# A change to a kernel

A Trainium2 kernel in raw Bass. Each change is traced through the code before it is run; then its result is given, and at the end why.

## The inputs

The reference program's inputs, by name, type and shape:

~~~text
x: float32 [1250, 1024]
src: int32 [40000]
dst: int32 [40000]
L0_gnn_rms_w: float32 [1024]
L0_gnn_W_down: float32 [1024, 256]
L0_gnn_Wl: float32 [256, 256]
L0_gnn_Wr: float32 [256, 256]
L0_gnn_att: float32 [4, 64]
L0_gnn_W_up: float32 [256, 1024]
L0_mix_Wq: float32 [1024, 1024]
L0_mix_bq: float32 [1024]
L0_mix_Wk: float32 [1024, 1024]
L0_mix_bk: float32 [1024]
L0_mix_Wv: float32 [1024, 1024]
L0_mix_bv: float32 [1024]
L0_mix_Wo: float32 [1024, 1024]
L0_mix_bo: float32 [1024]
L0_ffn_gate_w: float32 [512, 1024]
L0_ffn_up_w: float32 [512, 1024]
L0_ffn_down_w: float32 [1024, 512]
L0_ffn_s_in: float32 [1]
L0_ffn_s_in_down: float32 [1]
~~~

## The kernel

This version passes the check below. Parts that the changes do not touch are left out, as marked.

~~~python
import math
from contextlib import ExitStack
import concourse.bass as bass
from concourse import mybir
ALU = mybir.AluOpType
ACT = mybir.ActivationFunctionType
AX = mybir.AxisListType
F32 = mybir.dt.float32
BF16 = mybir.dt.bfloat16
I32 = mybir.dt.int32
U8 = mybir.dt.uint8
P = 128
N = 1250
E = 40000
D = 1024
HID = 256
H = 4
DH = HID // H
MR = DH + 1
HR = DH + 2
SLOPE = 0.2
ROW = H * HR
I = 512
C = 10
NC = 128
NP = NC * C
LAST_ROWS = N - NC * (C - 1)
# ... lines 28 to 36 stand in the diff
PIECES = 4
TP = TC // PIECES
FAR = 1.0e30
# ... lines 40 to 42 left out
QB = 16
SCALE = (D // 16) ** -0.5
EXPONENT = 0x7F800000
TIE_UP = 1.0 + 2.0 ** -22
# ... lines 47 to 57 stand in the diff
        g += [("hid", 2 * n, "act"), ("hid", 2 * n + 1, "act")]
    g += [("lr", c, "act") for c in range(C)] + [("lin", 0, "act")]
    for kind, eng in (("gram", "act"), ("p", "dve"), ("kv", "dve"), ("t1", "act"), ("t2", "act")):
# ... lines 61 to 65 left out
def gps_layer(nc, x, src, dst, rms_w, w_down, wl, wr, att, w_up, wq, bq, wk_t, bk, wv_t, bv,
# ... lines 67 to 70 left out
    count = {"act": 0, "dve": 0}
    for _, _, e in groups:
        count[e] += 1
        taken.append(count[e])
    with ExitStack() as ctx:
        def sb(name, shape, dt=F32):
            return ctx.enter_context(nc.sbuf_tensor(name, shape, dt))
        def ps(name, shape, dt=F32):
            return ctx.enter_context(nc.psum_tensor(name, shape, dt))
        def sem(name):
# ... lines 81 to 87 stand in the diff
        xhat = big_b[0:NC, :].rearrange("p (c d) -> p c d", c=C)
# ... lines 89 to 98 left out
        xr_sb = sb("xr_sb", [NC, C, H * MR])
        round_mem = sb("round_mem", [P, 4 * (R + 1) * ROW + SLOTS * H + R * HID])
        xg = [round_mem[0:NC, i * (R + 1) * ROW:(i + 1) * (R + 1) * ROW].rearrange("p (j f) -> p j f", j=R + 1)
              for i in range(4)]
        m0 = 4 * (R + 1) * ROW
        beside = round_mem[0:NC, m0:m0 + SLOTS * H].rearrange("p (j h) -> p j h", h=H)
        msum = round_mem[0:NC, m0 + SLOTS * H:m0 + SLOTS * H + R * HID]
        xg_mem = round_mem[:, 0:4752]
        m_mem = round_mem[:, 4752:7872]
        prod_mem = round_mem[:, 7872:]
        acc_sb = sb("acc_sb", [NC, C, ROW])
        z = sb("z", [NC, 3, R + 1, H])
        pz = sb("pz", [NC, 2, R + 1, H])
        idx = sb("idx", [NC, C, SLOTS], I32)
        unused = sb("unused", [NC, C, SLOTS], U8)
        att_sb = sb("att_sb", [P, H, DH])
# ... lines 115 to 124 stand in the diff
        rrms = sb("rrms", [NC, C])
# ... lines 126 to 139 left out
        top_first = sb("top_first", [NC, C, H])
        tick = sb("tick", [P, 2])
        flags = sb("flags", [P, 2])
# ... lines 143 to 145 left out
        tp = ps("tp", [P, 2, HALF])
# ... lines 147 to 149 left out
        edges_in = sem("edges_in")
# ... lines 151 to 156 stand in the diff
        bo_in = sem("bo_in")
# ... lines 158 to 162 left out
        xg_in = [sem(f"xg_in{i}") for i in range(4)]
        pool_const = sem("pool_const")
# ... lines 165 to 172 left out
        tot_done, off_done, csr_done = sem("tot_done"), sem("off_done"), sem("csr_done")
# ... lines 174 to 178 left out
        over_edge, over_near, over_idx, over_xg, over_z, over_e, over_dve = (
            sem(f"over_{k}") for k in ("edge", "near", "idx", "xg", "z", "e", "dve"))
        start_done, idx_done = sem("start_done"), sem("idx_done")
        acc_full = sem("acc_full")
        acc_taken = {"act": sem("acc_taken_act"), "dve": sem("acc_taken_dve")}
# ... lines 184 to 191 left out
        lin_done, rescaled = sem("lin_done"), sem("rescaled")
        z_done, e_done, mul_done, sum_done = sem("z_done"), sem("e_done"), sem("mul_done"), sem("sum_done")
        gnn_norm = sem("gnn_norm")
# ... lines 195 to 203 left out
        base = xhat
# ... lines 205 to 220 left out
        blocks_of = tail_mem[0:NC, 7 * I + 2 * NP:7 * I + 2 * NP + 8 * NB].rearrange("p (a b) -> p a b", a=8)
# ... lines 222 to 227 stand in the diff
        wt = xg_mem[:, behind:behind + D]
        wq_bf = [xg_mem[:, behind + D + i * I:behind + D + (i + 1) * I].bitcast(BF16) for i in range(2)]
# ... lines 230 to 239 left out
        hist = m_mem[0:DG_HI, 1440:1472]
        hist_inc = m_mem[0:DG_HI, 1472:1504]
        hist_exc = m_mem[0:DG_HI, 1504:1536]
# ... lines 243 to 248 stand in the diff
        node_row = xg_mem[0:EP, 0:N]
        place_of = xg_mem[0:EP, N:2 * N]
# ... lines 251 to 255 left out
        before = m_mem[0:EP, 1600:1600 + EP]
# ... lines 257 to 260 left out
        next_edge, left = over[:, 0:C], over[:, 10:10 + C]
# ... lines 262 to 281 left out
        read_by = {3 + 2 * i + h: index_of[kind, 7 + 8 * h] + 1
# ... lines 283 to 288 stand in the diff
        @block.sync
        def _(sp):
# ... lines 291 to 293 left out
                sp.dma_start(dst_next[EP - 1:EP, :], dst[E - 1:E].rearrange("(p t) -> p t", t=1)).then_inc(edges_in, 16)
# ... lines 295 to 301 stand in the diff
            sp.dma_start(wlr_sb[:, :, HID:2 * HID], wr.rearrange("(k p) d -> p k d", p=P)).then_inc(gnn_w_in, 16)
            with nc.allow_non_contiguous_dma(reason="columns of small vectors"):
                for v, to in ((rms_w, rms_col), (bv, bv_col), (bq, bq_col)):
                    sp.dma_start(to[:], v.rearrange("(k p) -> p k", p=P)).then_inc(consts_in, 16)
            sp.dma_start(att_sb[:, :, 0:DH], att.unsqueeze(0).to_broadcast([P, H, DH])).then_inc(consts_in, 16)
            sp.dma_start(s_in_bc[:, 0:1], s_in.rearrange("(a b) -> a b", a=1).to_broadcast([P, 1])).then_inc(consts_in, 16)
            sp.dma_start(s_in_bc[:, 1:2], s_in_down.rearrange("(a b) -> a b", a=1).to_broadcast([P, 1])).then_inc(consts_in, 16)
# ... lines 309 to 311 left out
            for q in range(12):
                if q == 1:
# ... lines 314 to 325 stand in the diff
                if q == 8:
# ... lines 327 to 349 left out
            sp.dma_start(wgu_sb, gu_dram).then_inc(tail_w_in, 16)
# ... lines 351 to 356 stand in the diff
                sp.dma_start(x_tile[c % 2][0:n, :], x[c * NC:c * NC + n, :]).then_inc(tail_x_in[c % 2], 16)
            for c in range(C):
                sp.wait_ge(y_done, c + 1)
                n = rows(c)
                sp.dma_start(out[c * NC:c * NC + n, :], base[0:n, c, :]).then_inc(stored, 16)
            sp.wait_ge(stored, 16 * C)
        @block.gpsimd
        def _(pool):
            steps = [0]
            def step(ins):
                steps[0] += 1
                ins.then_inc(pool_step, 1)
                pool.wait_ge(pool_step, steps[0])
# ... lines 370 to 383 left out
            step(nc.gpsimd.affine_select(out=ident[:], in_=ident[:], compare_op=ALU.not_equal, fill=1.0,
                                         base=0, pattern=[[-1, P]], channel_multiplier=1))
            nc.gpsimd.tensor_copy(identb[:], ident[:]).then_inc(pool_const, 1)
            step(nc.gpsimd.memset(tri[:], 1.0))
            nc.gpsimd.affine_select(out=tri[:], in_=tri[:], compare_op=ALU.is_gt, fill=0.0, base=0,
                                    pattern=[[1, DG_HI]], channel_multiplier=-1).then_inc(pool_const, 1)
            nc.gpsimd.iota(iota_i, pattern=[[1, 64]], base=0, channel_multiplier=0).then_inc(pool_const, 1)
            nc.gpsimd.iota(node_i, pattern=[[NC, C]], base=0, channel_multiplier=1).then_inc(pool_const, 1)
            nc.gpsimd.memset(minus_half[:], -0.5).then_inc(pool_const, 1)
# ... lines 393 to 404 stand in the diff
            pool.wait_ge(gnn_w_in, 48)
            nc.gpsimd.tensor_tensor(wd_sb, wd_sb, rms_col[:].unsqueeze(2).to_broadcast([P, KB, HID]),
# ... lines 407 to 410 left out
            nc.gpsimd.partition_all_reduce(flags_all[:, 0:1], flags[:, 0:1], P, bass.bass_isa.ReduceOp.max).then_inc(flag_all, 1)
            largest_weight(0)
            enter_piece(0)
# ... lines 414 to 419 stand in the diff
            nc.gpsimd.partition_all_reduce(flags_all[:, 1:2], flags[:, 1:2], P, bass.bass_isa.ReduceOp.max).then_inc(flag_all, 1)
            pool.wait_ge(order_done, 1)
            unordered = pool.value_load(flags_i[0:1, 0:1], min_val=0, max_val=1)
            with pool.If(unordered > 0):
                pool.wait_ge(sort_count, 1)
                nc.gpsimd.iota(is_node.bitcast(I32), pattern=[[1, N]], base=0, channel_multiplier=0).then_inc(sort_const, 1)
# ... lines 426 to 441 left out
            for n in (1, 2):
                largest_weight(n)
                enter_piece(4 * n)
                for q in range(4 * n, 4 * n + 4):
                    if q < 4 * n + 3:
# ... lines 447 to 453 stand in the diff
            pool.wait_ge(table_out, 16)
            rounds_over = pool.value_load(flags_i[0:1, 1:2], min_val=0, max_val=E)
            with pool.If(rounds_over > 0):
                pool.wait_ge(wq_tp, 12)
                with pool.Fori(0, rounds_over) as r:
                    for c in range(C):
# ... lines 460 to 466 left out
                        for j in range(R):
                            pool.indirect_dma_start(xg[0][:, j, :], None, msg_table,
                                                    bass.IndirectOffsetOnAxis(idx_over[:, j:j + 1], 0)).then_inc(over_xg, 16)
                pool.wait_ge(over_done, 1)
            def add_x(c):
                if c < C:
                    if c == 0:
                        pool.wait_ge(acc_taken["act"], count["act"])
# ... lines 475 to 519 stand in the diff
                    invert_deviation(c)
# ... lines 521 to 534 left out
        def _(pe):
# ... lines 536 to 578 left out
            def turn_weights(first, last):
                for q in range(first, last):
# ... lines 581 to 583 left out
                    for k in range(KB):
                        mm = nc.tensor.transpose(tpb[:, q % 2, k * P:(k + 1) * P], wq_bf[q % 2][:, k * P:(k + 1) * P], identb[:])
                    mm.then_inc(wq_tp, 1)
            turn_weights(0, 1)
# ... lines 588 to 594 stand in the diff
                group("lr", c, [(lambda a: a[0:NC, :], hid_t[:, k, c * NC:(c + 1) * NC], wlr_sb[:, k, :],
# ... lines 596 to 656 left out
            pe.wait_ge(acc_taken["dve"], taken[index_of["bias", 1]])
            for i in range(2 * C):
                c, h = divmod(i, 2)
                cols = slice(h * HALF, (h + 1) * HALF)
                group("base", i, [(lambda a: a[0:NC, :], xhat_t[:, k, c * NC:(c + 1) * NC], mat_a[:, k, cols], k == 0, False)
                                  for k in range(KB)] + [(lambda a: a[0:NC, :], ones_row[:, 0:NC], bias_row[:, cols], False, True)])
# ... lines 663 to 674 stand in the diff
                    pe.wait_ge(x2_done, c)
                else:
                    pe.wait_ge(acc_taken["act"], count["act"])
                pe.wait_ge(gt_taken, c + 1)
                for h in range(2):
                    for k in range(2):
                        mm = nc.tensor.matmul(acc[0:NC, h, :], gnn_tr[:, k, c * NC:(c + 1) * NC],
# ... lines 682 to 699 left out
            def down(c):
# ... lines 701 to 711 left out
                for h in range(2):
                    for k in range(4):
                        mm = nc.tensor.matmul(tp[0:NC, h, :], h_t[c % 2][:, k, 0:NC], wdn_sb[:, k, h * HALF:(h + 1) * HALF],
# ... lines 715 to 720 stand in the diff
                if 0 <= k < C:
                    gate_up(k)
                if 0 <= k - 1 < C:
# ... lines 724 to 731 stand in the diff
            at = max(at, freed.get(n - 4, 0))
            if i == 0 and kind in ("p", "kv", "t1", "t2", "base"):
# ... lines 734 to 738 left out
            round_of[n] = max(0, math.ceil((at - ROUND_0_AT) / ROUND_STEP))
# ... lines 740 to 748 stand in the diff
                act.wait_ge(rstd2_done, c + 1)
                if c >= 2:
                    act.wait_ge(q_done, c - 1)
                nc.scalar.activation(ln2[c % 2], base[:, c, :], ACT.Identity, scale=rstd[:, c:c + 1],
                                     bias=less_mean[:, c:c + 1]).then_inc(ln2_done, 1)
            def take_attention(c):
                act.wait_ge(gt_tp, c + 1)
                nc.scalar.copy(gnn_tr[:, :, c * NC:(c + 1) * NC],
                               tp[:, c % 2, 0:2 * NC].rearrange("p (k n) -> p k n", k=2)).then_inc(gt_taken, 1)
# ... lines 758 to 766 left out
            def take(n):
                kind, i, _ = groups[n]
# ... lines 769 to 772 left out
                if kind == "hid":
                    nn, mm = divmod(i, 2)
                    nc.scalar.copy(hid_t[:, mm, nn * NH2:(nn + 1) * NH2], a[:, 0:NH2]).then_inc(t, 1)
# ... lines 776 to 782 stand in the diff
                                         a[0:NC, HID:2 * HID].rearrange("p (h d) -> p h d", d=DH), ACT.Copy,
                                         scale=rrms[:, i:i + 1]).then_inc(t, 1)
                elif kind == "lin":
                    for c in range(C):
                        b = 2 * H * c
                        nc.scalar.activation(acc_sb[:, c, DH:ROW:HR], a[0:NC, b:b + H], ACT.Copy, scale=rrms[:, c:c + 1])
                        ins = nc.scalar.activation(xr_sb[:, c, DH:H * MR:MR], a[0:NC, b + H:b + 2 * H], ACT.Copy,
                                                   scale=rrms[:, c:c + 1])
# ... lines 791 to 829 left out
            with act.If(rounds_over > 0):
                with act.Fori(0, rounds_over) as r:
                    for c in range(C):
# ... lines 833 to 863 stand in the diff
                if 0 <= c < C:
# ... lines 865 to 867 left out
                    nc.scalar.activation(silu[c % 2], acc[0:NC, 2, :], ACT.Silu, scale=cscale[0:NC, 0:1]).then_inc(silu_done, 1)
# ... lines 869 to 881 left out
        def _(dve):
            steps = [0]
            def step(ins):
                steps[0] += 1
                ins.then_inc(dve_step, 1)
                dve.wait_ge(dve_step, steps[0])
# ... lines 888 to 911 left out
            def block_max(to, v):
# ... lines 913 to 918 stand in the diff
# ... lines 919 to 921 left out
            for c in range(C):
                nc.vector.tensor_scalar(xhat[:, c, :], xhat[:, c, :], mean_var[:, c, 0:1], rstd[:, c:c + 1],
                                        ALU.subtract, ALU.mult).then_inc(xhat_done, 1)
# ... lines 925 to 935 stand in the diff
            step(nc.vector.tensor_tensor(step_down[:, TC - 1:TC], dst_next, dst_i[:, TC - 1:TC], ALU.subtract))
            step(nc.vector.tensor_reduce(flags[0:EP, 0:1], step_down, AX.X, ALU.min))
            nc.vector.tensor_scalar(flags[0:EP, 0:1], flags[0:EP, 0:1], 0.0, None, ALU.is_lt).then_inc(flag_in, 1)
# ... lines 939 to 996 left out
            step(nc.vector.tensor_copy(hist, hist_ps))
            step(nc.vector.tensor_tensor_scan(hist_inc, ones32, hist, 0.0, ALU.mult, ALU.add))
# ... lines 999 to 1017 stand in the diff
            nc.vector.tensor_copy(flags_i[:, 1:2], over_f).then_inc(order_done, 1)
            dve.wait_ge(order_done, 2)
            unordered = dve.value_load(flags_i[0:1, 0:1], min_val=0, max_val=1)
            with dve.If(unordered > 0):
                dve.wait_ge(wq_tp, 4)
                dve.nop().then_inc(sort_count, 1)
# ... lines 1024 to 1056 left out
            for n in (1, 2):
# ... lines 1058 to 1060 left out
                for q in range(4 * n, 4 * n + 4):
                    if q < 4 * n + 3:
# ... lines 1063 to 1070 stand in the diff
                        step(nc.vector.tensor_tensor(t_idx, t_idx, lt_idx, ALU.mult))
                        step(nc.vector.tensor_tensor(unused[:], slot_b, deg_b, ALU.is_gt))
                        nc.vector.tensor_tensor(idx[:], t_idx, node_b, ALU.add).then_inc(idx_done, 1)
                    piece_rounded(q)
                weight_end(n)
            for k in range(KB):
                ins = nc.vector.tensor_reduce(colsum[:, k:k + 1], xhat_t[:, k, :], AX.X, ALU.add)
            ins.then_inc(colsum_done, 1)
            def take(n):
                kind, i, _ = groups[n]
                dve.wait_ge(acc_full, n + 1)
                a = acc[:, n % 4, :]
                t = acc_taken["dve"]
                h, m = divmod(i, 8)
                cols = slice(h * HALF, (h + 1) * HALF)
                if kind == "p0":
                    nc.vector.scalar_tensor_tensor(p0_sb[:], bv_col[:], float(N), a[:, 0:KB], ALU.mult, ALU.add).then_inc(t, 1)
                elif kind == "p":
                    dve.wait_ge(vb_in, 32)
                    nc.vector.scalar_tensor_tensor(mat_b[:, m, cols], bv_bc[:, cols], colsum[:, m:m + 1], a,
                                                   ALU.mult, ALU.add).then_inc(t, 1)
                elif kind == "kv":
                    nc.vector.scalar_tensor_tensor(mat_a[:, m, cols], bk_bc[:, cols], p0_sb[:, m:m + 1], a,
                                                   ALU.mult, ALU.add).then_inc(t, 1)
                elif kind == "bias":
                    dve.wait_ge(bo_in, 16)
                    cols = slice(i * HALF, (i + 1) * HALF)
                    nc.vector.scalar_tensor_tensor(bias_row[:, cols], a[0:1, :], SCALE, bias_row[:, cols],
                                                   ALU.mult, ALU.add).then_inc(t, 1)
            m4 = msum.rearrange("p (j h d) -> p j h d", j=R, d=DH)
# ... lines 1101 to 1117 stand in the diff
                    step(nc.vector.tensor_scalar(den, heads[:, :, MR], 1e-16, None, ALU.add))
                    step(nc.vector.reciprocal(den, den))
                    nc.vector.tensor_tensor(gnn_out[c].rearrange("p (h d) -> p h d", d=DH), heads[:, :, 0:DH],
                                            den.unsqueeze(2).to_broadcast([NC, H, DH]), ALU.mult).then_inc(gnn_norm, 1)
# ... lines 1122 to 1124 left out
            with dve.If(rounds_over > 0):
                seq = [0]
                def link(ins, r):
                    seq[0] += 1
# ... lines 1129 to 1136 stand in the diff
                    for c in range(C):
                        node = node_f[:, c:c + 1]
                        nc.vector.tensor_scalar(edge_i, next_edge[:, c:c + 1], float(E), None, ALU.min).then_inc(over_edge, 1)
# ... lines 1140 to 1170 left out
            def residual(c):
                dve.wait_ge(x2_full, c + 1)
                dve.wait_ge(base_done, c + 1)
                nc.vector.tensor_tensor(base[:, c, :].rearrange("p (a b) -> p a b", a=2), acc[0:NC, 0:2, :],
                                        base[:, c, :].rearrange("p (a b) -> p a b", a=2), ALU.add).then_inc(x2_done, 1)
                dve.wait_ge(x2_done, c + 1)
                nc.vector.bn_stats(stats[:, 0, :], base[:, c, 0:HALF])
                step(nc.vector.bn_stats(stats[:, 1, :], base[:, c, HALF:D]))
                step(nc.vector.bn_aggr(mean_var[:, c, :], stats[:].rearrange("p a b -> p (a b)")))
                nc.vector.tensor_scalar(less_mean[:, c:c + 1], mean_var[:, c, 0:1], -1.0, None, ALU.mult)
                nc.vector.tensor_scalar(small[:, c:c + 1], mean_var[:, c, 1:2], LN_EPS, None, ALU.add).then_inc(stats2_done, 1)
            def tail_scales(k):
                lo, hi = 0 if k + 1 < C else D // QB, NB if k - 1 >= 0 else D // QB
                if k == -1:
                    nc.vector.tensor_copy(tail_g[:, 0:D // QB], s_in_bc[0:NC, 0:1].to_broadcast([NC, D // QB]))
                    step(nc.vector.tensor_copy(tail_g[:, D // QB:], s_in_bc[0:NC, 1:2].to_broadcast([NC, I // QB])))
                if k - 1 >= 0:
                    c = k - 1
                    dve.wait_ge(silu_done, c + 1)
                    nc.vector.scalar_tensor_tensor(hidden, acc[0:NC, 3, :], cscale[0:NC, 1:2], silu[c % 2], ALU.mult, ALU.mult).then_inc(hid_done, 1)
                    dve.wait_ge(hid_done, c + 1)
                    ins = block_max(tail_max[:, D // QB:], hidden)
                if k + 1 < C:
                    dve.wait_ge(ln2_done, k + 2)
                    ins = block_max(tail_max[:, 0:D // QB], ln2[(k + 1) % 2])
                step(ins)
                if k >= 1:
                    dve.wait_ge(q_done, k)
                if k >= 3:
                    dve.wait_ge(h_done, k - 2)
                sc8, inv = tail_factors[k % 2]
                scales(tail_max[:, lo:hi], tail_g[:, lo:hi], (sc8[:, lo:hi], inv[:, lo:hi]),
                       (blocks_of[:, 2, lo:hi], blocks_of[:, 3, lo:hi])).then_inc(tail_scaled, 1)
# ... lines 1204 to 1213 left out
            def finish(c):
                dve.wait_ge(down_full, c + 1)
# ... lines 1216 to 1251 stand in the diff
                if k <= C:
                    tail_scales(k)
# ... lines 1254 to 1280 left out
~~~

## The check

Each version is built for the chip and then run in the instruction-level simulator with its race detector on. The run must end, and the outputs must be finite and agree with the reference within bounds. A version can fail by a data race, a semaphore race, a deadlock, NaN or inf, wrong values, a read of memory that it has not written, or a refusal by the build. The simulator fills memory that was never written with NaN and refuses most reads of bytes that still belong to an earlier tile. The race detector takes semaphore waits and drains, with what follows from them, as order. Queue order serves between TensorE's matmuls and transposes, except in the row-tile case below; on another engine it does not order a compute instruction's write after an earlier compute instruction's read, whatever the distance. It also counts as data races, when nothing orders them, two engines on one PSUM bank and 32-partition quadrant, reads included; two matmuls from different row tiles of one tiling mode into one bank and quadrant; and two Pool instructions in which different Q7 cores both read or both write the same 16 partitions, the cores being counted from each operand's start partition. A wait on an engine's compute instruction covers its earlier compute instructions. Most reads of SBUF or PSUM bytes last written under another tensor's name are refused, padding included.

## Change 1, to the kernel above

~~~diff
--- before.py
+++ after.py
@@ -28,9 +28,9 @@
 EP = 125
 KB = D // P
 R = 6
-RPC = 9
-SLOTS = R * RPC
-LAST = C * RPC - 1
+CAPS = (54, 41, 38, 36, 34, 33, 32, 30, 28, 26)
+SLOTS = max(CAPS)
+DEG_MAX, KEY_STEP = 1023.0, 2048.0
 PAD = 64
 DG_HI, DG_LO = 40, 32
 TC = E // EP
@@ -47,11 +47,22 @@
 HALF = 512
 NH2 = NP // 5
 GRAM_AT, GROUP_STEP = 115.0, {"gram": 9.0, "p0": 28.0, "base": 7.7}
-ROUND_0_AT, ROUND_STEP = 204.0, 8.2
+ROUND_0_AT, ROUND_STEP = 260.0, 9.4
 GRAM = ([(m, 1) for m in range(4)] + [(m, 0) for m in range(4)] + [(m, 1) for m in range(4, 8)]
         + [(m, 0) for m in range(4, 8)])
 def rows(c):
     return NC if c < C - 1 else LAST_ROWS
+def rounds():
+    out = []
+    for c, cap in enumerate(CAPS):
+        turns = -(-cap // R)
+        cuts = [cap * i // turns for i in range(turns + 1)]
+        out += [(c, cuts[r], cuts[r + 1] - cuts[r], r == 0, r == turns - 1) for r in range(turns)]
+    return out
+ROUNDS = rounds()
+LAST = len(ROUNDS) - 1
+LAST_OF = [g for g, (_, _, _, _, last) in enumerate(ROUNDS) if last]
+GATHERED = [sum(ROUNDS[i][2] for i in range(g % 4, g + 1, 4)) for g in range(LAST + 1)]
 def product_groups():
     g = []
     for n in range(5):
@@ -81,7 +92,10 @@
             return ctx.enter_context(nc.semaphore(name))
         msg_table = nc.dram_tensor("msg_table", (NP, ROW), F32, kind="Internal").ap()
         src_table = nc.dram_tensor("src_table", (1, E + PAD), I32, kind="Internal").ap()
-        csr_dram = nc.dram_tensor("csr_dram", (2, DG_HI * DG_LO), F32, kind="Internal").ap()
+        csr_dram = nc.dram_tensor("csr_dram", (3, DG_HI * DG_LO), F32, kind="Internal").ap()
+        perm_dram = nc.dram_tensor("perm_dram", (NP, 3), F32, kind="Internal").ap()
+        xr_table = nc.dram_tensor("xr_table", (NP, H * MR), F32, kind="Internal").ap()
+        gnn_dram = nc.dram_tensor("gnn_dram", (NP, HID), F32, kind="Internal").ap()
         gu_dram = nc.dram_tensor("gu_dram", (P, KB, D), BF16, kind="Internal").ap()
         dn_dram = nc.dram_tensor("dn_dram", (P, 4, D), BF16, kind="Internal").ap()
         big_b = sb("big_b", [P, C * D])
@@ -115,10 +129,11 @@
         watt = sb("watt", [P, 4, H])
         ident = sb("ident", [P, P])
         identb = sb("identb", [P, P], BF16)
-        start_f = sb("start_f", [NC, C])
+        placed = sb("placed", [NC, C, 3])
+        node_f, start_f, deg_f = (placed[:, :, i] for i in range(3))
         start_i = sb("start_i", [NC, C], I32)
-        deg_f = sb("deg_f", [NC, C])
-        node_f = sb("node_f", [NC, C])
+        node_pi = sb("node_pi", [NC, C], I32)
+        cap_f = sb("cap_f", [NC, C])
         mean_var = sb("mean_var", [NC, C, 2])
         stats = sb("stats", [NC, 2, 6])
         rstd = sb("rstd", [NC, C])
@@ -151,6 +166,9 @@
         consts_in = sem("consts_in")
         src_copied = sem("src_copied")
         csr_out, csr_in = sem("csr_out"), sem("csr_in")
+        rank_done, perm_out, perm_in = sem("rank_done"), sem("perm_out"), sem("perm_in")
+        xr_out, xr_in = sem("xr_out"), sem("xr_in")
+        gnn_out_sem, gnn_in = sem("gnn_out"), [sem("gnn_in0"), sem("gnn_in1")]
         w_in = [sem("w_in0"), sem("w_in1")]
         table_out = sem("table_out")
         vb_in = sem("vb_in")
@@ -222,6 +240,7 @@
         tail_max, tail_g = blocks_of[:, 0], blocks_of[:, 1]
         tail_factors = [(blocks_of[:, 4 + 2 * i], blocks_of[:, 5 + 2 * i]) for i in range(2)]
         gnn_out = [xr_sb[:, c, 0:HID] for c in range(C)]
+        gnn_nat = [acc_sb[:, c, 0:HID] for c in range(C)]
         wgu_sb = wslot[1][:, :].bitcast(BF16).rearrange("p (k d) -> p k d", k=KB)
         wdn_sb = wslot[0][:, 0:4 * I].bitcast(BF16).rearrange("p (k d) -> p k d", k=4)
         behind = (R + 1) * ROW
@@ -243,6 +262,15 @@
         ones32 = m_mem[0:DG_HI, 1536:1568]
         node_i = m_mem[0:NC, 1568:1578].bitcast(I32)
         t_idx = m_mem[0:NC, 1600:1600 + C * SLOTS].rearrange("p (c j) -> p c j", c=C)
+        key_row = xg_mem[0:NC, 0:NP]
+        is_above = m_mem[0:NC, 640:640 + NP // 2].bitcast(BF16)
+        unplaced = m_mem[0:NC, 1900:1930].rearrange("p (c t) -> p c t", t=3)
+        key_col = m_mem[0:NC, 1930:1930 + C]
+        rank_f = m_mem[0:NC, 1940:1940 + C]
+        rank_i = m_mem[0:NC, 1950:1950 + C].bitcast(I32)
+        key = m_mem[0:DG_HI, 1960:1960 + DG_LO]
+        key_node_i = m_mem[0:DG_HI, 2000:2000 + DG_LO].bitcast(I32)
+        key_node = m_mem[0:DG_HI, 2040:2040 + DG_LO]
         lt_idx = m_mem[0:NC, 2144:2144 + C * SLOTS].rearrange("p (c j) -> p c j", c=C)
         dst_next = m_mem[0:EP, 1580:1581].bitcast(I32)
         step_down = m_mem[0:EP, 320 + TC:320 + 2 * TC]
@@ -283,6 +311,8 @@
                    for i, kind in enumerate(("p", "kv", "t1", "t2")) for h in range(2)}
         def view(n, d=HALF):
             return wslot[n % 2][:, :].rearrange("p (k d) -> p k d", d=d)
+        def top_slot(g):
+            return ROUNDS[g][2] if g <= LAST else R
         block = ctx.enter_context(nc.Block())
         def turned_after(i):
             return [4 + i] if i < 8 else []
@@ -295,7 +325,7 @@
             for c in range(C):
                 n = rows(c)
                 if c == C - 1:
-                    sp.wait_ge(pool_const, 8)
+                    sp.wait_ge(pool_const, 9)
                 sp.dma_start(xhat[0:n, c, :], x[c * NC:c * NC + n, :]).then_inc(x_in[c], 16)
             sp.dma_start(wd_sb, w_down.rearrange("(k p) d -> p k d", p=P)).then_inc(gnn_w_in, 16)
             sp.dma_start(wlr_sb[:, :, 0:HID], wl.rearrange("(k p) d -> p k d", p=P)).then_inc(gnn_w_in, 16)
@@ -314,12 +344,20 @@
                     sp.wait_ge(csr_done, 1)
                     sp.dma_start(csr_dram[0].rearrange("(a b) -> a b", a=DG_HI), hist_exc).then_inc(csr_out, 16)
                     sp.dma_start(csr_dram[1].rearrange("(a b) -> a b", a=DG_HI), hist).then_inc(csr_out, 16)
-                    sp.wait_ge(csr_out, 32)
+                    sp.dma_start(csr_dram[2].rearrange("(a b) -> a b", a=DG_HI), key).then_inc(csr_out, 16)
+                    sp.wait_ge(csr_out, 48)
                     with nc.allow_non_contiguous_dma(reason="one value per node"):
-                        sp.dma_start(start_f[:], csr_dram[0, 0:NP].rearrange("(c p) -> p c", p=NC)).then_inc(csr_in, 16)
-                        sp.dma_start(deg_f[:], csr_dram[1, 0:NP].rearrange("(c p) -> p c", p=NC)).then_inc(csr_in, 16)
+                        sp.dma_start(key_row, csr_dram[2].unsqueeze(0).to_broadcast([NC, NP])).then_inc(csr_in, 16)
+                        sp.dma_start(key_col, csr_dram[2].rearrange("(c p) -> p c", p=NC)).then_inc(csr_in, 16)
+                        sp.dma_start(unplaced[:, :, 1], csr_dram[0].rearrange("(c p) -> p c", p=NC)).then_inc(csr_in, 16)
+                        sp.dma_start(unplaced[:, :, 2], csr_dram[1].rearrange("(c p) -> p c", p=NC)).then_inc(csr_in, 16)
+                if q == 3:
+                    sp.wait_ge(perm_out, 16 * C)
+                    with nc.allow_non_contiguous_dma(reason="three values per place"):
+                        sp.dma_start(placed[:], perm_dram.rearrange("(c p) t -> p c t", p=NC)).then_inc(perm_in, 16)
                 if q == 4:
                     sp.wait_ge(acc_taken["act"], taken[index_of["lin", 0]])
+                    sp.dma_start(xr_table.rearrange("(c p) f -> p c f", p=NC), xr_sb[:]).then_inc(xr_out, 16)
                     sp.dma_start(msg_table.rearrange("(c p) f -> p c f", p=NC), acc_sb[:]).then_inc(table_out, 16)
                     sp.wait_ge(w_quantized, 1)
                     sp.dma_start(view(2), uses[2][1]).then_inc(w_in[0], 16)
@@ -351,6 +389,11 @@
             sp.wait_ge(acc_full, len(groups))
             sp.dma_start(wup_sb, w_up.rearrange("(k p) d -> p k d", p=P)).then_inc(tail_w_in, 16)
             for c in range(C):
+                if c == 2:
+                    sp.wait_ge(gnn_out_sem, 16 * C)
+                    for i, cs in enumerate((slice(0, 2), slice(2, C))):
+                        sp.dma_start(acc_sb[:, cs, 0:HID],
+                                     gnn_dram.rearrange("(c p) f -> p c f", p=NC)[:, cs, :]).then_inc(gnn_in[i], 16)
                 if c >= 2:
                     sp.wait_ge(base_done, c - 1)
                 n = rows(c)
@@ -393,12 +436,13 @@
             nc.gpsimd.memset(ones32, 1.0).then_inc(pool_const, 1)
             nc.gpsimd.memset(xhat[:, C - 1, :], 0.0).then_inc(pool_const, 1)
             nc.gpsimd.memset(acc_sb[:], 1.0).then_inc(pool_const, 1)
+            nc.gpsimd.iota(key_node_i, pattern=[[1, DG_LO]], base=0, channel_multiplier=DG_LO).then_inc(pool_const, 1)
             nc.gpsimd.memset(tick[:], 1.0).then_inc(over_tick, 1)
             pool.wait_ge(over_tick, 1)
             pool.dma_start(src_table[0, 0:E].rearrange("(a b) -> a b", a=16), src.rearrange("(a b) -> a b", a=16)).then_inc(src_copied, 16)
             pool.dma_start(src_table[0, E:E + PAD].rearrange("(a b) -> a b", a=16),
                            src[0:PAD].rearrange("(a b) -> a b", a=16)).then_inc(src_copied, 16)
-            pool.wait_ge(pool_const, 8)
+            pool.wait_ge(pool_const, 9)
             pool.wait_ge(stats_done, 1)
             nc.gpsimd.tensor_tensor(rstd[:], small[:], minus_half[:], ALU.pow).then_inc(rstd_done, 1)
             pool.wait_ge(consts_in, 96)
@@ -414,6 +458,11 @@
             for q in range(4):
                 if q < 3:
                     enter_piece(q + 1)
+                if q == 3:
+                    pool.wait_ge(rank_done, 1)
+                    for c in range(C):
+                        pool.indirect_dma_start(perm_dram, bass.IndirectOffsetOnAxis(rank_i[:, c:c + 1], 0),
+                                                unplaced[:, c, :], None).then_inc(perm_out, 16)
                 leave_piece(q)
             pool.wait_ge(start_done, 1)
             pool.wait_ge(src_copied, 32)
@@ -447,7 +496,11 @@
                         enter_piece(q + 1)
                     leave_piece(q)
                     if q < 9:
+                        if q == 4:
+                            pool.wait_ge(xr_out, 16)
                         for c in range(2 * (q - 4), 2 * (q - 3)):
+                            pool.indirect_dma_start(xr_sb[:, c, :], None, xr_table,
+                                                    bass.IndirectOffsetOnAxis(node_pi[:, c:c + 1], 0)).then_inc(xr_in, 16)
                             pool.indirect_dma_start(neigh[:, c, :], None, src_table,
                                                     bass.IndirectOffsetOnAxis(start_i[:, c:c + 1], 1)).then_inc(neigh_in, 16)
             pool.wait_ge(idx_done, 1)
@@ -475,45 +528,55 @@
                     pool.wait_ge(tail_x_in[c % 2], 16 * (c // 2 + 1))
                     nc.gpsimd.tensor_tensor(base[:, c, :], base[:, c, :], x_tile[c % 2], ALU.add).then_inc(base_done, 1)
             def complete(g):
-                c, r = divmod(g, RPC)
-                if r == 0:
+                c, j0, n, first, _ = ROUNDS[g]
+                if first:
                     if g >= 1:
                         pool.wait_ge(lin_done, g)
-                    step(nc.gpsimd.tensor_scalar(beside, unused[:, c, :].unsqueeze(2).to_broadcast([NC, SLOTS, H]), FAR, None, ALU.mult))
-                    step(nc.gpsimd.tensor_tensor(beside, beside, xr_sb[:, c, DH:H * MR:MR].unsqueeze(1).to_broadcast([NC, SLOTS, H]), ALU.add))
-                pool.wait_ge(xg_in[g % 4], 16 * R * (g // 4 + 1))
-                lin = xg[g % 4][:, 0:R, DH:ROW:HR]
-                nc.gpsimd.tensor_tensor(lin, lin, beside[:, r * R:(r + 1) * R, :], ALU.add).then_inc(lin_done, 1)
+                    cap = CAPS[c]
+                    step(nc.gpsimd.tensor_scalar(beside[:, 0:cap, :], unused[:, c, 0:cap].unsqueeze(2).to_broadcast([NC, cap, H]), FAR, None, ALU.mult))
+                    step(nc.gpsimd.tensor_tensor(beside[:, 0:cap, :], beside[:, 0:cap, :],
+                                                 xr_sb[:, c, DH:H * MR:MR].unsqueeze(1).to_broadcast([NC, cap, H]), ALU.add))
+                pool.wait_ge(xg_in[g % 4], 16 * GATHERED[g])
+                lin = xg[g % 4][:, 0:n, DH:ROW:HR]
+                nc.gpsimd.tensor_tensor(lin, lin, beside[:, j0:j0 + n, :], ALU.add).then_inc(lin_done, 1)
+            def send_attention(c):
+                pool.wait_ge(gnn_norm, c + 1)
+                pool.indirect_dma_start(gnn_dram, bass.IndirectOffsetOnAxis(node_pi[:, c:c + 1], 0),
+                                        gnn_out[c], None).then_inc(gnn_out_sem, 16)
             def invert_deviation(c):
                 pool.wait_ge(stats2_done, c + 1)
                 step(nc.gpsimd.tensor_tensor(rstd[:, c:c + 1], small[:, c:c + 1], minus_half[:, 0:1], ALU.pow))
                 nc.gpsimd.tensor_tensor(less_mean[:, c:c + 1], less_mean[:, c:c + 1], rstd[:, c:c + 1],
                                         ALU.mult).then_inc(rstd2_done, 1)
             def rescale(g):
+                c, _, n, _, _ = ROUNDS[g]
                 if g >= 1:
                     pool.wait_ge(sum_done, g)
                 pool.wait_ge(e_done, g + 1)
-                nc.gpsimd.tensor_tensor(xg[g % 4][:, R, :].rearrange("p (h d) -> p h d", d=HR),
-                                        acc_sb[:, g // RPC, :].rearrange("p (h d) -> p h d", d=HR),
-                                        pz[:, g % 2, R, :].unsqueeze(2).to_broadcast([NC, H, HR]), ALU.mult).then_inc(rescaled, 1)
-            for g in range(C * RPC):
-                c, r = divmod(g, RPC)
-                if g == LAST - 1:
-                    add_x(0)
+                nc.gpsimd.tensor_tensor(xg[g % 4][:, n, :].rearrange("p (h d) -> p h d", d=HR),
+                                        acc_sb[:, c, :].rearrange("p (h d) -> p h d", d=HR),
+                                        pz[:, g % 2, n, :].unsqueeze(2).to_broadcast([NC, H, HR]), ALU.mult).then_inc(rescaled, 1)
+            for g, (c, j0, n, _, _) in enumerate(ROUNDS):
                 if g == 1:
                     pool.wait_ge(wq_tp, 12)
                 if g >= 3:
                     rescale(g - 3)
-                for j in range(R):
+                for j in range(n):
                     pool.indirect_dma_start(xg[g % 4][:, j, :], None, msg_table,
-                                            bass.IndirectOffsetOnAxis(idx[:, c, r * R + j:r * R + j + 1], 0)).then_inc(xg_in[g % 4], 16)
+                                            bass.IndirectOffsetOnAxis(idx[:, c, j0 + j:j0 + j + 1], 0)).then_inc(xg_in[g % 4], 16)
                 if g >= 1:
                     complete(g - 1)
+                if g - 5 in LAST_OF:
+                    send_attention(LAST_OF.index(g - 5))
             complete(LAST)
-            invert_deviation(0)
             for g in range(LAST - 2, LAST + 1):
                 rescale(g)
+            for c in range(C):
+                if LAST_OF[c] + 5 > LAST:
+                    send_attention(c)
+            add_x(0)
             add_x(1)
+            invert_deviation(0)
             for k in range(-1, C + 1):
                 c = k + 1
                 if 1 <= c < C:
@@ -588,7 +651,7 @@
             for c in range(C):
                 if c == 2:
                     pe.wait_ge(tot_done, 1)
-                    pe.wait_ge(pool_const, 8)
+                    pe.wait_ge(pool_const, 9)
                     nc.tensor.matmul(tp[0:DG_HI, 1, 0:1], tri, tot[:], start=True, stop=True).then_inc(off_done, 1)
                     turn_weights(1, 2)
                 pe.wait_ge(acc_taken["act"], taken[index_of["hid", 2 * (c // 2) + 1]])
@@ -663,12 +726,12 @@
             def turn_attention(c):
                 if c >= 2:
                     pe.wait_ge(gt_taken, c - 1)
-                pe.wait_ge(gnn_norm, c + 1)
+                pe.wait_ge(gnn_in[0 if c < 2 else 1], 16)
                 for k in range(2):
-                    mm = nc.tensor.transpose(tp[:, c % 2, k * NC:(k + 1) * NC], gnn_out[c][:, k * P:(k + 1) * P], ident[0:NC, 0:NC])
+                    mm = nc.tensor.transpose(tp[:, c % 2, k * NC:(k + 1) * NC], gnn_nat[c][:, k * P:(k + 1) * P], ident[0:NC, 0:NC])
                 mm.then_inc(gt_tp, 1)
-            for c in range(C - 1):
-                turn_attention(c)
+            pe.wait_ge(acc_taken["act"], count["act"])
+            turn_attention(0)
             pe.wait_ge(tail_w_in, 48)
             def up(c):
                 if c >= 1:
@@ -715,6 +778,8 @@
                                               start=(k == 0), stop=(k == 3))
                 mm.then_inc(down_full, 1)
             up(0)
+            for c in range(1, C):
+                turn_attention(c)
             for k in range(-1, C + 1):
                 if 0 <= k + 2 < C:
                     up(k + 2)
@@ -724,8 +789,6 @@
                     down(k - 1)
                 if 0 <= k + 1 < C:
                     turn_q(k + 1)
-                if k == -1:
-                    turn_attention(C - 1)
         round_of, freed, at = {}, {}, GRAM_AT
         for n in range(index_of["gram", 0], len(groups)):
             kind, i, _ = groups[n]
@@ -740,9 +803,7 @@
             freed[n] = max(at, ROUND_0_AT + round_of[n] * ROUND_STEP) + 1.5
         def due(engine, g):
             return [n for n in round_of if groups[n][2] == engine
-                    and (round_of[n] == g if g is not None else round_of[n] >= C * RPC)]
-        def gt_round(c):
-            return max((c + 1) * RPC + 2, 1 + max(g for g in range(C * RPC + 1) if due("act", g if g < C * RPC else None)))
+                    and (round_of[n] == g if g is not None else round_of[n] > LAST)]
         @block.scalar
         def _(act):
             def normalize(c):
@@ -776,7 +837,7 @@
                 elif kind == "lr":
                     if i == 0:
                         act.wait_ge(rstd_done, 2)
-                        act.wait_ge(pool_const, 8)
+                        act.wait_ge(pool_const, 9)
                     nc.scalar.activation(acc_sb[:, i, :].rearrange("p (h d) -> p h d", d=HR)[:, :, 0:DH],
                                          a[0:NC, 0:HID].rearrange("p (h d) -> p h d", d=DH), ACT.Copy, scale=rrms[:, i:i + 1])
                     nc.scalar.activation(xr_sb[:, i, :].rearrange("p (h d) -> p h d", d=MR)[:, :, 0:DH],
@@ -833,31 +894,27 @@
                         act.wait_ge(over_z, r * C + (c + 1))
                         nc.scalar.activation(pz[:, 0], z[:, 0], ACT.Exp, scale=-1.0).then_inc(over_e, 1)
                 act.wait_ge(over_done, 1)
-            for g in range(C * RPC):
-                c, r = divmod(g, RPC)
+            for g, (c, _, slots, _, _) in enumerate(ROUNDS):
                 for n in due("act", g):
                     if n not in handled:
                         take(n)
-                for i in range(C - 1):
-                    if gt_round(i) == g:
-                        take_attention(i)
-                if g == LAST - 1:
-                    normalize(0)
                 act.wait_ge(z_done, g + 1)
                 for h in range(H):
-                    ins = nc.scalar.activation(pz[:, g % 2, :, h], z[:, g % 3, :, h], ACT.Exp, scale=-1.0,
-                                               bias=z[:, (g + 1) % 3, R, h:h + 1])
+                    ins = nc.scalar.activation(pz[:, g % 2, 0:slots + 1, h], z[:, g % 3, 0:slots + 1, h], ACT.Exp, scale=-1.0,
+                                               bias=z[:, (g + 1) % 3, top_slot(g + 1), h:h + 1])
                 ins.then_inc(e_done, 1)
                 act.wait_ge(e_done, g + 1)
-                for j in range(R):
+                for j in range(slots):
                     for h in range(H):
                         cols = slice(h * HR, (h + 1) * HR)
                         ins = nc.scalar.activation(xg[g % 4][:, j, cols], xg[g % 4][:, j, cols], ACT.Copy, scale=pz[:, g % 2, j, h:h + 1])
                 ins.then_inc(mul_done, 1)
-            assert not due("act", None) and gt_round(C - 2) < LAST - 2
+            for n in due("act", None):
+                take(n)
+            for c in range(C):
+                take_attention(c)
+            normalize(0)
             for k in range(-1, C + 1):
-                if k == 0:
-                    take_attention(C - 1)
                 if 1 <= k + 1 < C:
                     normalize(k + 1)
                 c = k
@@ -913,6 +970,8 @@
                 return nc.vector.tensor_reduce(to, v.rearrange("p (b i) -> p b i", i=QB), AX.X, ALU.max,
                                                apply_absolute_value=True)
             for c in range(C):
+                nc.vector.memset(cap_f[:, c:c + 1], float(CAPS[c]))
+            for c in range(C):
                 dve.wait_ge(x_in[c], 16)
                 nc.vector.bn_stats(stats[:, 0, :], xhat[:, c, 0:HALF])
                 step(nc.vector.bn_stats(stats[:, 1, :], xhat[:, c, HALF:D]))
@@ -925,11 +984,12 @@
             step(nc.vector.tensor_tensor(small[:], rstd[:], rstd[:], ALU.mult))
             step(nc.vector.tensor_tensor(small[:], small[:], mean_var[:, :, 1], ALU.mult))
             nc.vector.tensor_scalar(small[:], small[:], RMS_EPS, None, ALU.add).then_inc(stats_done, 1)
-            dve.wait_ge(pool_const, 8)
+            dve.wait_ge(pool_const, 9)
             dve.wait_ge(edges_in, 48)
             step(nc.vector.tensor_copy(iota_f, iota_i))
             step(nc.vector.tensor_copy(iota_b, iota_i))
-            step(nc.vector.tensor_copy(node_f[:], node_i))
+            nc.vector.tensor_copy(unplaced[:, :, 0], node_i)
+            step(nc.vector.tensor_copy(key_node, key_node_i))
             step(nc.vector.memset(flags[:], 0.0))
             nc.vector.memset(top_first[:], FAR)
             nc.vector.tensor_tensor(step_down[:, 0:TC - 1], dst_i[:, 1:TC], dst_i[:, 0:TC - 1], ALU.subtract)
@@ -999,19 +1059,30 @@
             nc.vector.tensor_copy(tot[:], hist_inc[:, DG_LO - 1:DG_LO]).then_inc(tot_done, 1)
             step(nc.vector.tensor_tensor(hist_exc, hist_inc, hist, ALU.subtract))
             dve.wait_ge(off_done, 1)
-            nc.vector.tensor_scalar(hist_exc, hist_exc, tp[0:DG_HI, 1, 0:1], None, ALU.add).then_inc(csr_done, 1)
+            step(nc.vector.tensor_scalar(hist_exc, hist_exc, tp[0:DG_HI, 1, 0:1], None, ALU.add))
+            step(nc.vector.tensor_scalar(key, hist, DEG_MAX, KEY_STEP, ALU.min, ALU.mult))
+            nc.vector.tensor_tensor(key, key, key_node, ALU.add).then_inc(csr_done, 1)
             piece_scales(3)
             piece_rounded(2)
+            dve.wait_ge(csr_in, 64)
+            for c in range(C):
+                ins = nc.vector.tensor_scalar(is_above, key_row, key_col[:, c:c + 1], None, ALU.is_gt, ALU.add,
+                                              accum_out=rank_f[:, c:c + 1])
+            step(ins)
+            nc.vector.tensor_copy(rank_i, rank_f).then_inc(rank_done, 1)
             piece_rounded(3)
             weight_end(0)
-            dve.wait_ge(csr_in, 32)
-            step(nc.vector.tensor_reduce(flags[0:NC, 1:2], deg_f[:], AX.X, ALU.max))
-            nc.vector.tensor_copy(start_i[:], start_f[:]).then_inc(start_done, 1)
+            dve.wait_ge(perm_in, 16)
+            step(nc.vector.tensor_tensor(rank_f, deg_f, cap_f[:], ALU.subtract))
+            step(nc.vector.tensor_reduce(flags[0:NC, 1:2], rank_f, AX.X, ALU.max))
+            nc.vector.tensor_copy(node_pi[:], node_f)
+            step(nc.vector.tensor_copy(start_i[:], start_f))
+            dve.nop().then_inc(start_done, 1)
             dve.wait_ge(flag_all, 1)
             nc.vector.tensor_copy(flags_i[:, 0:1], flags_all[:, 0:1]).then_inc(order_done, 1)
             dve.wait_ge(flag_all, 2)
             over_f = flags_all[:, 1:2]
-            step(nc.vector.tensor_scalar(over_f, over_f, float(1 - SLOTS), 1.0 / R, ALU.add, ALU.mult))
+            step(nc.vector.tensor_scalar(over_f, over_f, 1.0, 1.0 / R, ALU.add, ALU.mult))
             step(nc.vector.tensor_scalar(over_f, over_f, 0.5 - 0.5 / R, 0.0, ALU.add, ALU.max))
             step(nc.vector.tensor_scalar(over_f, over_f, 1.5 * 2.0 ** 23, None, ALU.add))
             step(nc.vector.tensor_scalar(over_f, over_f, -1.5 * 2.0 ** 23, None, ALU.add))
@@ -1063,8 +1134,8 @@
                         piece_scales(q + 1)
                     if q == 10:
                         dve.wait_ge(neigh_in, 16 * C)
-                        node_b = node_f[:].unsqueeze(2).to_broadcast([NC, C, SLOTS])
-                        deg_b = deg_f[:].unsqueeze(2).to_broadcast([NC, C, SLOTS])
+                        node_b = node_f.unsqueeze(2).to_broadcast([NC, C, SLOTS])
+                        deg_b = deg_f.unsqueeze(2).to_broadcast([NC, C, SLOTS])
                         slot_b = iota_f[:, 0:SLOTS].unsqueeze(1).to_broadcast([NC, C, SLOTS])
                         step(nc.vector.tensor_tensor(t_idx, neigh, node_b, ALU.subtract))
                         step(nc.vector.tensor_tensor(lt_idx, slot_b, deg_b, ALU.is_lt))
@@ -1101,17 +1172,17 @@
             m_flat = msum.rearrange("p (j f) -> p j f", j=R)
             att_b = att_sb[0:NC].rearrange("p h d -> p (h d)").unsqueeze(1).to_broadcast([NC, R, HID])
             def add_receiver(g):
-                dve.wait_ge(xg_in[g % 4], 16 * R * (g // 4 + 1))
-                c = g // RPC
-                return nc.vector.tensor_tensor(m4, xg[g % 4][:, 0:R, :].rearrange("p j (h d) -> p j h d", d=HR)[:, :, :, 0:DH],
+                c, _, n, _, _ = ROUNDS[g]
+                dve.wait_ge(xg_in[g % 4], 16 * GATHERED[g])
+                return nc.vector.tensor_tensor(m4[:, 0:n], xg[g % 4][:, 0:n, :].rearrange("p j (h d) -> p j h d", d=HR)[:, :, :, 0:DH],
                                                xr_sb[:, c, :].rearrange("p (h d) -> p h d", d=MR)[:, :, 0:DH].unsqueeze(1)
-                                               .to_broadcast([NC, R, H, DH]), ALU.add)
+                                               .to_broadcast([NC, n, H, DH]), ALU.add)
             def close(g):
-                c, r = divmod(g, RPC)
+                c, _, n, _, last = ROUNDS[g]
                 dve.wait_ge(mul_done, g + 1)
                 dve.wait_ge(rescaled, g + 1)
-                nc.vector.tensor_reduce(acc_sb[:, c, :], xg[g % 4].rearrange("p j f -> p f j"), AX.X, ALU.add).then_inc(sum_done, 1)
-                if r == RPC - 1:
+                nc.vector.tensor_reduce(acc_sb[:, c, :], xg[g % 4][:, 0:n + 1, :].rearrange("p j f -> p f j"), AX.X, ALU.add).then_inc(sum_done, 1)
+                if last:
                     dve.wait_ge(sum_done, g + 1)
                     heads = acc_sb[:, c, :].rearrange("p (h d) -> p h d", d=HR)
                     den = stats[:, 0, 0:H]
@@ -1129,8 +1200,9 @@
                     ins.then_inc(over_dve, 1)
                     dve.wait_ge(over_dve, seq[0] if r is None else r * LINKS + (3 + seq[0]))
                 LINKS = 18 * C
-                nc.vector.tensor_scalar(next_edge, start_f[:], float(SLOTS), None, ALU.add).then_inc(over_dve, 1)
-                nc.vector.tensor_scalar(left, deg_f[:], float(-SLOTS), None, ALU.add).then_inc(over_dve, 1)
+                dve.wait_ge(xr_in, 16 * C)
+                nc.vector.tensor_tensor(next_edge, start_f, cap_f[:], ALU.add).then_inc(over_dve, 1)
+                nc.vector.tensor_tensor(left, deg_f, cap_f[:], ALU.subtract).then_inc(over_dve, 1)
                 nc.vector.tensor_copy(slot_f, iota_f[:, 0:R]).then_inc(over_dve, 1)
                 dve.wait_ge(over_dve, 3)
                 with dve.Fori(0, rounds_over) as r:
@@ -1216,36 +1288,35 @@
                 nc.vector.scalar_tensor_tensor(base[:, c, :].rearrange("p (a b) -> p a b", a=2), tp[0:NC, 0:2, :],
                                                cscale[0:NC, 2:3], base[:, c, :].rearrange("p (a b) -> p a b", a=2),
                                                ALU.mult, ALU.add).then_inc(y_done, 1)
+            dve.wait_ge(xr_in, 16 * C)
             step(add_receiver(0))
-            for g in range(C * RPC):
-                c, r = divmod(g, RPC)
+            for g, (c, _, slots, first, _) in enumerate(ROUNDS):
                 for n in due("dve", g):
                     take(n)
-                if g == LAST - 2:
-                    residual(0)
-                if g == LAST:
-                    tail_scales(-1)
-                zz, top = z[:, g % 3], z[:, (g + 1) % 3, R, :]
+                zz, top = z[:, g % 3], z[:, (g + 1) % 3, top_slot(g + 1), :]
                 if g >= 2:
                     dve.wait_ge(e_done, g - 1)
-                step(nc.vector.scalar_tensor_tensor(m_flat, m_flat, 0.0, att_b, ALU.max, ALU.mult))
-                step(nc.vector.tensor_reduce(zz[:, 0:R, :], m4, AX.X, ALU.add))
+                step(nc.vector.scalar_tensor_tensor(m_flat[:, 0:slots], m_flat[:, 0:slots], 0.0, att_b[:, 0:slots], ALU.max, ALU.mult))
+                step(nc.vector.tensor_reduce(zz[:, 0:slots, :], m4[:, 0:slots], AX.X, ALU.add))
                 dve.wait_ge(lin_done, g + 1)
-                step(nc.vector.tensor_tensor(zz[:, 0:R, :], zz[:, 0:R, :], xg[g % 4][:, 0:R, DH:ROW:HR], ALU.add))
-                if r == 0:
+                step(nc.vector.tensor_tensor(zz[:, 0:slots, :], zz[:, 0:slots, :], xg[g % 4][:, 0:slots, DH:ROW:HR], ALU.add))
+                if first:
                     if g >= 1:
                         dve.wait_ge(e_done, g)
-                    step(nc.vector.tensor_copy(zz[:, R, :], top_first[:, c, :]))
-                nc.vector.tensor_reduce(top, zz.rearrange("p j h -> p h j"), AX.X, ALU.min).then_inc(z_done, 1)
+                    step(nc.vector.tensor_copy(zz[:, slots, :], top_first[:, c, :]))
+                nc.vector.tensor_reduce(top, zz[:, 0:slots + 1].rearrange("p j h -> p h j"), AX.X, ALU.min).then_inc(z_done, 1)
                 dve.wait_ge(z_done, g + 1)
-                if g + 1 < C * RPC:
+                if g < LAST:
                     step(add_receiver(g + 1))
                 if g >= 1:
                     close(g - 1)
+            close(LAST)
+            for n in due("dve", None):
+                take(n)
+            residual(0)
+            tail_scales(-1)
+            residual(1)
             rows_rounded(0)
-            residual(1)
-            close(LAST)
-            assert not due("dve", None)
             for k in range(C + 2):
                 if 1 <= k and k + 1 < C:
                     residual(k + 1)
~~~

### Trace

1. The diff, in order.
- Constants: RPC becomes CAPS (54 down to 26); SLOTS stays 54. ROUNDS, LAST_OF and GATHERED are new.
- DRAM: csr_dram grows to 3 rows; perm_dram, xr_table and gnn_dram are new.
- SBUF: placed holds node_f, start_f and deg_f; node_pi and cap_f are new. Views of xg_mem and m_mem hold the keys and ranks.
- Semaphores: rank_done, perm_out/in, xr_out/in, gnn_out, gnn_in[2]. pool_const goes from 8 to 9.
- Sync: key and rank DMAs, placed load, xr_table store, load of gnn_nat.
- Pool: key iota, perm scatter, xr_sb gather, variable rounds, send_attention, add_x moved.
- PE: turn_attention reads gnn_nat, mostly after up(0).
- ACT and DVE: variable rounds, ranking, tail moved behind the rounds.

2. Round table. Caps 54, 41, 38, 36, 34, 33, 32, 30, 28, 26 over R = 6 give 9, 7, 7, 6, 6, 6, 6, 5, 5, 5 turns, 62 rounds, LAST = 61. LAST_OF is 8, 15, 22, 28, 34, 40, 46, 51, 56, 61. For 41 the cuts are 0, 5, 11, 17, 23, 29, 35, 41, so n ≤ 6. GATHERED[g] sums n over rounds of the same parity mod 4, which matches one 16 per gather. Counts agree.

3. Keys. `key = min(deg, 1023)*2048 + node` is at most 2,096,383, below 2^24, so exact in fp32 and unique. The iota with multiplier 32 numbers the 40 × 32 histogram properly. The rank counts greater keys, so it is a permutation of 0..1279, and perm_dram's 1280 rows are all written once. csr_in gets four increments, 64, as awaited. unplaced column 0 comes from DVE, columns 1 and 2 from the DMAs DVE awaited before rank_done. Does the repeated write of is_above race? Each accumulator is a separate column, and nothing reads is_above; the `step` on the last one covers the earlier ones before rank_f is read.

4. Scratch overlap. key_row ends at 1280, under `behind` = 7·264 = 1848 where wt begins. t_idx (1600..2140) covers unplaced and the keys, but DVE writes it after perm_in, so the scatter has read them. Views in lines 230-239 and 251-260 are left out and cannot be compared.

5. Overflow count. For d = deg − cap, (d+1)/6 + 0.417 rounds to 0 at d = −1, to 1 at d = 0 and d = 5. That is the ceiling for deg+1 slots including the node itself. Correct.

6. z, pz and xg with n < R. Round g writes its top into z[(g+1)%3] at slot n of round g+1, which that round reads as the last of slots+1. ACT's reads of that buffer in round g−2 are closed by `dve.wait_ge(e_done, g - 1)`. pz[g%2] is rewritten after z_done g+1, which follows close(g−2) with its waits on mul_done and rescaled. Gathers into xg[g%4] follow rescale(g−3), whose sum_done g−3 covers close(g−4). All closed.

7. xr_sb. It is written by ACT in lr and lin, stored by Sync after lin is taken (`xr_out` 16), and then overwritten by Pool's DMAs: `pool.indirect_dma_start(xr_sb[:, c, :], None, xr_table, ...).then_inc(xr_in, 16)`, after `pool.wait_ge(xr_out, 16)`. So write after read is closed. Who waits for the new bytes? DVE has `dve.wait_ge(xr_in, 16 * C)` before add_receiver(0), and again in the overflow branch. Pool itself has a reader: complete(0) does `tensor_tensor(beside..., xr_sb[:, c, DH:H * MR:MR]...)`. Is Pool ordered after xr_in there?

8. Pool's path from the gather to that read: `pool.wait_ge(idx_done, 1)`, `pool.wait_ge(table_out, 16)`, the branch on rounds_over, then g = 0 gathers. At g = 1 come wq_tp 12, six gathers, and complete(0). Within complete(0) `if g >= 1` skips lin_done, and the beside operations precede the xg_in wait. idx_done comes from DVE after `dve.wait_ge(neigh_in, 16 * C)`, not xr_in; DVE's xr_in wait stands later, after the weight pieces. wq_tp and table_out come from PE and from a Sync DMA and do not carry xr_in. over_done would carry it, but only when rounds_over > 0.

9. Does neigh_in stand in for xr_in, as each neigh gather is issued after the xr gather of its c on Pool's queue? The Trainium skill's DMA page says two DMAs through one engine are not ordered and names the completion semaphore of the first DMA as the order an author has. It also says a strongly ordered increment lands after earlier writes of the same SDMA engine, which makes a stale read unlikely on the chip. No wait on `xr_in` precedes this read. For c = 1, complete(9) follows rescale waits on e_done, hence DVE's xr_in, so only chunk 0 is read with no wait on xr_in before it.

10. Remaining places. send_attention(0) at g = 13 needs gnn_norm 1, which needs close(8) in DVE round 9; Pool did rescale(8) at g = 11. No cycle. The loop sends c = 8 at g = 61 and the tail sends c = 9. Sync waits gnn_out 160 before loading acc_sb, which follows every rescale and close through gnn_norm.

11. Tail. PE does turn_attention(0), up(0), then turns 1 to 9; ACT takes all ten before normalize(0). DVE's residual(0) needs up(0) and add_x(0); tail_scales(-1) needs normalize(0), which needs invert_deviation(0) and the takes; residual(1) needs up(1), which needs x2_done 1. The chain ends. tp banks alternate and turn c waits gt_taken c−1. The first down follows all takes through ln2.

12. Forecast. The scheduling and arithmetic hold. The one fault found, and only a likely one, is Pool's read of xr_sb chunk 0 in complete(0) with no wait on xr_in, met in round 0 when no overflow round runs. It should be reported as a data race, unless the order of Pool's DMA queue is credited through neigh_in.

Verdict before the run: it fails with a data race (chance of passing: 30 in 100).

### Result

The version failed with a data race.

~~~text
RaceCondition: Single-core race (core 0)
WRITE(round_mem) without proper synchronization with prior op WRITE(round_mem) which is DVE instruction #142, but this WRITE is only synchronized with DVE instructions through #140.
Prior Instruction I-7199 : DVE TensorScalarPtr wait:S[csr_in]>=64 out=[dt.bfloat16@round_mem_set+10784:[[18288, 128], [1, 1280]], dt.float32@round_mem_set+6692:[[9144, 128], [1, 1]]] in=[dt.float32@round_mem_set:[[9144, 128], [1, 1280]], dt.float32@round_mem_set+6682:[[9144, 128], [1, 1]]] op0=AluOpType.is_gt reverse0=False op1=AluOpType.add reverse1=False apply_transpose=False is_tensor_scalar_addr=False is_scalar_tensor_tensor=False is_tensor_tensor_scan=False negate_second_output=False 
Current Instruction I-7200 : DVE TensorScalarPtr out=[dt.bfloat16@round_mem_set+10784:[[18288, 128], [1, 1280]], dt.float32@round_mem_set+6693:[[9144, 128], [1, 1]]] in=[dt.float32@round_mem_set:[[9144, 128], [1, 1280]], dt.float32@round_mem_set+6683:[[9144, 128], [1, 1]]] op0=AluOpType.is_gt reverse0=False op1=AluOpType.add reverse1=False apply_transpose=False is_tensor_scalar_addr=False is_scalar_tensor_tensor=False is_tensor_tensor_scan=False negate_second_output=False 
~~~

## Trying a fix

The message names two DVE writes of `round_mem`: I-7199, which is DVE #142, and I-7200, synchronized only through #140. Their main outputs are the same 1280 bf16 elements at +10784, which is `is_above`; their accumulators, +6692 and +6693, are separate columns of `rank_f`. The rank loop rewrites `is_above` for each c, and only the last comparison goes through `step(ins)`. An unread result still makes a write after a write. Each comparison needs a completion wait before the next, so `step` moves inside the loop; separate outputs would take ten scratch rows. Perhaps Pool has another missing wait, suspected in step 8 of the trace: `complete(0)` reads `xr_sb` before any `xr_in` wait. A wait on all ten gathers at g == 1 supplies it.

~~~diff
--- before.py
+++ after.py
@@ -560,4 +560,5 @@
                 if g == 1:
                     pool.wait_ge(wq_tp, 12)
+                    pool.wait_ge(xr_in, 16 * C)
                 if g >= 3:
                     rescale(g - 3)
@@ -1067,7 +1068,6 @@
             dve.wait_ge(csr_in, 64)
             for c in range(C):
-                ins = nc.vector.tensor_scalar(is_above, key_row, key_col[:, c:c + 1], None, ALU.is_gt, ALU.add,
-                                              accum_out=rank_f[:, c:c + 1])
-            step(ins)
+                step(nc.vector.tensor_scalar(is_above, key_row, key_col[:, c:c + 1], None, ALU.is_gt, ALU.add,
+                                             accum_out=rank_f[:, c:c + 1]))
             nc.vector.tensor_copy(rank_i, rank_f).then_inc(rank_done, 1)
             piece_rounded(3)
~~~

Each `step` raises `dve_step` once and waits for its own count, so one comparison finishes before the next overwrites `is_above`, and `rank_f` is complete before the integer copy. All ten `xr_in` increments come from gathers issued earlier on Pool, so the wait for 160 cannot form a cycle. The remaining risk is a fault the first race hid, above all an overlap of the new `xg_mem` and `m_mem` views with left-out ones. Chance of passing: 66 in 100.

The patched version passed the check.

The run confirms that the reported race is gone and that no other fault shows under the check; the patched version was not run on a chip. Stepping each comparison orders the ten writes of `is_above`, which removes the reported fault; no value in the printed code depended on that order. "Pool has another missing wait" is not proven, since the failing run reported only the writes of `is_above`. Overlaps of the new views with views in left-out lines cannot be checked from the printed code; the passing run alone speaks for them.

## Why change 1 failed

The deciding rule is the race detector's: queue order on DVE does not order two writes to the same bytes, even when nobody reads them. The check states that waits and drains count as order, and the failing run shows it for this pair. Before the change there was no ranking loop, and so not this pair of writes.

Whether a chip would be harmed was not run. `is_above` is thrown away and the accumulators go to separate columns, so the order of the writes carries no value.

The trace in hindsight. The forecast reached a data race by another cause than the reported one: step 8 blamed Pool's read of `xr_sb`. Step 3 asked exactly the right question and closed it falsely: "the `step` on the last one covers the earlier ones before rank_f is read" holds for later readers, but leaves the ten writes unordered among themselves. Step 12's "The one fault found" therefore missed it. The failing run reported another pair, and the patched version has the `xr_in` wait in it. Step 9 itself gives the reason why a stale read there is unlikely on the chip. The buffer reuse of step 6 and the 62 rounds of step 2 recount correctly. Step 4 could not compare the views in the left-out lines, and said so.

To carry over. When a loop adds instructions on one engine, check their discarded main outputs as well as the accumulators: repeated writes to the same scratch bytes need a wait or a drain between one and the next under this check, on an engine other than TensorE, and a wait after the last orders only what follows.
